# A change to a kernel

A Trainium2 kernel in Tile for eight cores. Each change is traced through the code before it is run; then its result is given, and at the end why.

## The inputs

From the reference program:

~~~python
kernel_name = 'mk_prb_d1_jaxref_r4_a5697a'
_drawn_inputs = setup_float32
def setup_float32(seed: int=0):
    np.random.seed(seed)
    _w = jnp.asarray
    def _L0_attn_setup():
        import jax, jax.numpy as jnp
        import numpy as np
        DIM = 256
        B, N = (8, 1024)
        EPS = 1e-06
        key = jax.random.key(0)
        k1, k2, k3, k4 = jax.random.split(key, 4)
        x = jax.random.normal(k1, (B, N, DIM), dtype=jnp.float32)
        s = 1.0 / np.sqrt(DIM)
        W_qkv = jax.random.uniform(k2, (3 * DIM, DIM), jnp.float32, -s, s)
        W_out = jax.random.uniform(k3, (DIM, DIM), jnp.float32, -s, s)
        b_out = jax.random.uniform(k4, (DIM,), jnp.float32, -s, s)
        return {'x': x, 'W_qkv': W_qkv, 'W_out': W_out, 'b_out': b_out}
    _L0_attn_in = _L0_attn_setup()
    def _L0_ffn_setup():
        import jax, jax.numpy as jnp
        import numpy as np
        B, T, C = (2, 128, 256)
        I = 1024
        E = 8
        K = 2
        key = jax.random.key(0)
        ks = jax.random.split(key, 8)
        s = 0.02
        return {'x': jax.random.normal(ks[0], (B, T, C), jnp.float32), 'Wr1': jax.random.normal(ks[1], (C, C // 4), jnp.float32) * s, 'br1': jnp.zeros((C // 4,), jnp.float32), 'Wr2': jax.random.normal(ks[2], (C // 4, E), jnp.float32) * s, 'br2': jnp.zeros((E,), jnp.float32), 'Ws1': jax.random.normal(ks[3], (C, I), jnp.float32) * s, 'bs1': jnp.zeros((I,), jnp.float32), 'Ws2': jax.random.normal(ks[4], (I, C), jnp.float32) * s, 'bs2': jnp.zeros((C,), jnp.float32), 'We1': jax.random.normal(ks[5], (E, C, I), jnp.float32) * s, 'be1': jnp.zeros((E, I), jnp.float32), 'We2': jax.random.normal(ks[6], (E, I, C), jnp.float32) * s, 'be2': jnp.zeros((E, C), jnp.float32)}
    _L0_ffn_in = _L0_ffn_setup()
    _d = {'L0_attn_x': _L0_attn_in['x'], 'L0_attn_W_qkv': _L0_attn_in['W_qkv'], 'L0_attn_W_out': _L0_attn_in['W_out'], 'L0_attn_b_out': _L0_attn_in['b_out'], 'L0_ffn_Wr1': _L0_ffn_in['Wr1'], 'L0_ffn_br1': _L0_ffn_in['br1'], 'L0_ffn_Wr2': _L0_ffn_in['Wr2'], 'L0_ffn_br2': _L0_ffn_in['br2'], 'L0_ffn_Ws1': _L0_ffn_in['Ws1'], 'L0_ffn_bs1': _L0_ffn_in['bs1'], 'L0_ffn_Ws2': _L0_ffn_in['Ws2'], 'L0_ffn_bs2': _L0_ffn_in['bs2'], 'L0_ffn_We1': _L0_ffn_in['We1'], 'L0_ffn_be1': _L0_ffn_in['be1'], 'L0_ffn_We2': _L0_ffn_in['We2'], 'L0_ffn_be2': _L0_ffn_in['be2']}
    _x0 = _d['L0_attn_x']
    _d['L0_attn_x'] = jax.random.normal(jax.random.fold_in(jax.random.key(0), 1), (8, 512, 256), dtype=_x0.dtype)
    del _x0
    return _d
def setup_float32(seed=0):
    import zlib
    import numpy as np
    out = dict(_drawn_inputs(seed))
    spreads = {'L0_ffn_br1': (0.0, 0.1),
     'L0_ffn_br2': (0.0, 0.1),
     'L0_ffn_bs1': (0.0, 0.1),
     'L0_ffn_bs2': (0.0, 0.1),
     'L0_ffn_be1': (0.0, 0.35),
     'L0_ffn_be2': (0.0, 0.1)}
    factors = {'L0_attn_W_qkv': 3.697, 'L0_attn_W_out': 3.624}
    for name, (base, spread) in spreads.items():
        noise = np.random.default_rng([zlib.crc32(name.encode()), seed]).standard_normal(out[name].shape)
        drawn = base * np.exp(spread * noise) if base else spread * noise
        out[name] = jnp.asarray(drawn.astype(out[name].dtype))
    for name, factor in factors.items():
        out[name] = (out[name] * factor).astype(out[name].dtype)
    return out
def setup_inputs():
    return {k: jnp.asarray(v).astype(jnp.bfloat16) for k, v in setup_float32(0).items()}
~~~

## The kernel

This version passes the check below.

~~~python
import concourse.bass as bass
from concourse import mybir
from concourse.libnrt import CoreAddress, get_dma_mask_from_physical, logical_to_physical_core_id
from concourse.masks import make_identity, make_upper_triangular
BF = mybir.dt.bfloat16
F32 = mybir.dt.float32
I32 = mybir.dt.int32
ALU = mybir.AluOpType
ACTF = mybir.ActivationFunctionType
AX = mybir.AxisListType
ET = mybir.EngineType
GROUPS = [list(range(8))]
E = 8
C2, POOL0, TS, NT = 118, 128, 32, 8
PLACES = (1, 2, 2, 1, 1, 1)
STARTS = [TS * sum(PLACES[:i]) for i in range(len(PLACES))]
SLOTS = POOL0 + TS * NT
MID = SLOTS // 2
FAR = 9000.0
def input_shard_spec():
    return {"L0_attn_x": (("core_a", "core_b", "hbm"), None, None)}
def kernel(tc, ins, outs):
    nc = tc.nc
    x = ins["L0_attn_x"]
    out = outs[0]
    mm = nc.tensor.matmul
    tr = nc.tensor.transpose
    V = nc.vector
    with (
        tc.manual_schedule(engines={ET.PE, ET.Activation, ET.DVE, ET.Pool}),
        tc.sbuf_pool(name="const", bufs=1) as cp,
        tc.sbuf_pool(name="work", bufs=4) as wp,
        tc.psum_pool(name="ph", bufs=3) as ph,
        tc.psum_pool(name="pa", bufs=1) as pa,
        tc.psum_pool(name="py", bufs=2) as py,
    ):
        xs = cp.tile([128, 4, 256], BF, name="xs")
        xv = x[0].rearrange("(t p) c -> p t c", p=128)
        nc.sync.dma_start(xs[:, 0, :], xv[:, 0, :])
        nc.scalar.dma_start(xs[:, 1, :], xv[:, 1, :])
        nc.sync.dma_start(xs[:, 2:4, :], xv[:, 2:4, :])
        wr1 = cp.tile([128, 2, 64], BF, name="wr1")
        nc.sync.dma_start(wr1[:], ins["L0_ffn_Wr1"].rearrange("(k p) j -> p k j", p=128))
        ws1 = cp.tile([128, 2, 1024], BF, name="ws1")
        nc.sync.dma_start(ws1[:], ins["L0_ffn_Ws1"].rearrange("(k p) i -> p k i", p=128))
        br1 = cp.tile([64, 1], BF, name="br1")
        nc.sync.dma_start(br1[:], ins["L0_ffn_br1"][:].unsqueeze(1))
        wr2 = cp.tile([65, 8], BF, name="wr2")
        nc.sync.dma_start(wr2[0:64, :], ins["L0_ffn_Wr2"][:, :])
        nc.sync.dma_start(wr2[64:65, :], ins["L0_ffn_br2"][:].unsqueeze(0))
        bs1 = cp.tile([128, 8], BF, name="bs1")
        nc.sync.dma_start(bs1[:], ins["L0_ffn_bs1"].rearrange("(p b) -> p b", b=8))
        wv = cp.tile([128, 2, 256], BF, name="wv")
        nc.sync.dma_start(wv[:], ins["L0_attn_W_qkv"][512:768, :].rearrange("(t p) c -> p t c", p=128))
        woT = cp.tile([128, 2, 256], BF, name="woT")
        nc.sync.dma_start_transpose(woT[:], ins["L0_attn_W_out"][:, :])
        ws2 = cp.tile([128, 8, 256], BF, name="ws2")
        nc.sync.dma_start(ws2[:], ins["L0_ffn_Ws2"].rearrange("(p b) c -> p b c", b=8))
        wqT = cp.tile([128, 2, 512], BF, name="wqT")
        nc.sync.dma_start_transpose(wqT[:], ins["L0_attn_W_qkv"][0:512, :])
        be1 = cp.tile([128, 8, 8], BF, name="be1")
        nc.sync.dma_start(be1[:], ins["L0_ffn_be1"].rearrange("e (p b) -> p e b", b=8))
        nc.scalar.preload_act_table(ACTF.Sqrt)
        warm = cp.tile([128, 512], BF, name="warm")
        V.memset(warm[:], 0.0)
        ident = cp.tile([128, 128], BF, name="ident")
        make_identity(nc, ident[:])
        utri = cp.tile([128, 128], BF, name="utri")
        make_upper_triangular(nc, utri[:], val=1.0, diag=False)
        iota8 = cp.tile([128, 8], F32, name="iota8")
        nc.gpsimd.iota(iota8[:], pattern=[[1, 8]], base=0, channel_multiplier=0, allow_small_or_imprecise_dtypes=True)
        riota = cp.tile([128, 8], F32, name="riota")
        nc.gpsimd.iota(riota[:], pattern=[[-1, 8]], base=7, channel_multiplier=0, allow_small_or_imprecise_dtypes=True)
        iota = cp.tile([128, SLOTS], BF, name="iota")
        nc.gpsimd.iota(iota[:], pattern=[[1, SLOTS]], base=1 - MID, channel_multiplier=0, allow_small_or_imprecise_dtypes=True)
        eps = cp.tile([128, 1], F32, name="eps")
        V.memset(eps[:], 1e-5)
        onesq = cp.tile([128, 128], BF, name="onesq")
        V.memset(onesq[:], 1.0)
        r1T = cp.tile([65, 512], BF, name="r1T")
        dsel = cp.tile([128, 4, SLOTS], BF, name="dsel")
        dgat = cp.tile([128, 4, SLOTS], BF, name="dgat")
        h2 = cp.tile([128, 8, 128], BF, name="h2")
        bsel = cp.tile([10, 128], BF, name="bsel")
        subv = cp.tile([128, 8], F32, name="subv")
        flov = cp.tile([128, 8], F32, name="flov")
        basev = cp.tile([128, 8], F32, name="basev")
        posv = cp.tile([128, 8], F32, name="posv")
        starts = cp.tile([128, 6], F32, name="starts")
        sizes = cp.tile([128, 6], F32, name="sizes")
        for c, (tile_, vals) in enumerate((
            (subv, [1e6, 1e6, float(C2), 0, 0, 0, 0, 0]),
            (flov, [0, 0, 0.5, 0, 0, 0, 0, 0]),
            (basev, [FAR + 1000.0, FAR + 1000.0, 0] + [float(C2)] * 5),
            (posv, [0] * 8),
            (starts, [float(v) for v in STARTS]),
            (sizes, [float(TS * v) for v in PLACES]),
        )):
            nc.gpsimd.memset(tile_[:], vals[-1])
            for i, v in enumerate(vals):
                if v != vals[-1]:
                    nc.gpsimd.memset(tile_[:, i : i + 1], v)
        b2 = cp.tile([10, 256], BF, name="b2")
        wvo = cp.tile([128, 2, 256], BF, name="wvo")
        xT = cp.tile([128, 2, 512], BF, name="xT")
        wup = py.tile([128, 2, 512], F32, name="wup", tag="y")
        for i in range(8):
            mm(wup[:, i % 2, :], warm[:, 0:128], warm[:], start=True, stop=True)
        xn = cp.tile([128, 4, 256], BF, name="xn")
        st = cp.tile([128, 4, 6], F32, name="st")
        mv = cp.tile([128, 4, 2], F32, name="mv")
        rstd = cp.tile([128, 4], F32, name="rstd")
        def stats(t):
            V.bn_stats(st[:, t, :], xs[:, t, :])
        def aggr(h):
            for t in (2 * h, 2 * h + 1):
                V.bn_aggr(mv[:, t, :], st[:, t, :])
            hv = slice(2 * h, 2 * h + 2)
            nc.scalar.activation(rstd[:, hv], mv[:, hv, 1], ACTF.Sqrt, bias=eps[:])
        def norm(h):
            hv = slice(2 * h, 2 * h + 2)
            V.reciprocal(rstd[:, hv], rstd[:, hv])
            for t in (2 * h, 2 * h + 1):
                V.tensor_scalar(xn[:, t, :], xs[:, t, :], mv[:, t, 0:1], rstd[:, t : t + 1], ALU.subtract, ALU.mult)
        def x_T(j, a, b):
            for t in range(a, b):
                for k in range(2):
                    tr(xtp[j][:, k, (t - a) * 128 : (t - a + 1) * 128], xn[:, t, k * 128 : (k + 1) * 128], ident[:])
        xtp = [ph.tile([128, 2, 128], BF, name=f"xtp{j}", tag="h") for j in range(2)]
        xtp.append(py.tile([128, 2, 256], BF, name="xtp2", tag="y"))
        stats(0)
        stats(1)
        aggr(0)
        stats(2)
        norm(0)
        x_T(0, 0, 1)
        nc.scalar.copy(xT[:, :, 0:128], xtp[0][:])
        x_T(1, 1, 2)
        stats(3)
        aggr(1)
        nc.scalar.preload_act_table(ACTF.Silu)
        V.tensor_copy(xT[:, :, 128:256], xtp[1][:])
        norm(1)
        nc.gpsimd.memset(r1T[64:65, :], 1.0)
        perm = cp.tile([1, 9], I32, name="perm")
        nc.gpsimd.memset(perm[:], 0)
        nc.gpsimd.dma_start(b2[0:8, :], ins["L0_ffn_be2"][:, :])
        nc.gpsimd.dma_start(b2[8:9, :], ins["L0_ffn_bs2"][:].unsqueeze(0))
        nc.gpsimd.dma_start(b2[9:10, :], ins["L0_attn_b_out"][:].unsqueeze(0))
        class Dense:
            def __init__(self, wa, wb, bias, last=True, rank=None):
                self.bias, self.last, self.hts, self.hps, self.yp = bias, last, {}, {}, None
                if rank is None:
                    self.w1 = lambda k, i: wa[:, k, i::8]
                    self.w2 = lambda i: wb[:, i, :]
                else:
                    self.w1 = lambda k, i: wa[:, bass.ds(rank, 1), k, i::8].squeeze(1)
                    self.w2 = lambda i: wb[:, bass.ds(rank, 1), i, :].squeeze(1)
            def fc1(self, i):
                hp = ph.tile([128, 512], F32, name="hp", tag="h")
                for k in range(2):
                    mm(hp[:], self.w1(k, i), xT[:, k, :], start=k == 0, stop=k == 1)
                self.act(i, hp[:])
            def fc1_part(self, i, a, b, hp=None):
                if a == 0:
                    self.hps[i] = ph.tile([128, 512], F32, name="hp", tag="h")[:] if hp is None else hp
                for k in range(2):
                    mm(self.hps[i][:, a:b], self.w1(k, i), xT[:, k, a:b], start=(a == 0 and k == 0), stop=k == 1, skip_group_check=True)
            def act(self, i, hp):
                h = wp.tile([128, 512], BF, name="h")
                nc.scalar.activation(h[:], hp, ACTF.Silu, bias=self.bias(i))
                self.hts[i] = h
            def fc2(self, i):
                if self.yp is None:
                    self.yp = py.tile([128, 4, 256], F32, name="yp", tag="y")
                for t in range(4):
                    mm(self.yp[:, t, :], self.hts[i][:, t * 128 : (t + 1) * 128], self.w2(i),
                       start=(i == 0 and t % 2 == 0), stop=(i == 7 and self.last), skip_group_check=True)
            def steps(self):
                out = []
                for i in range(10):
                    if i < 8:
                        out.append(lambda i=i: self.fc1(i))
                    if i >= 2:
                        out.append(lambda i=i: self.fc2(i - 2))
                return out
        acc = cp.tile([128, 4, 256], F32, name="acc")
        ob = cp.tile([128, 4, 256], BF, name="ob")
        sh = Dense(ws1, ws2, lambda i: bs1[:, i : i + 1])
        S = [lambda f=f, i=i: f(i) for f, i in (
            (sh.fc1, 4), (sh.fc1, 5), (sh.fc2, 0), (sh.fc2, 1), (sh.fc1, 6), (sh.fc2, 2), (sh.fc1, 7), (sh.fc2, 3),
            (sh.fc2, 4), (sh.fc2, 5), (sh.fc2, 6), (sh.fc2, 7))]
        pr = ph.tile([64, 512], F32, name="pr", tag="h")
        def router(a, b):
            for k in range(2):
                mm(pr[:, a:b], wr1[:, k, :], xT[:, k, a:b], start=(a == 0 and k == 0), stop=k == 1, skip_group_check=True)
        early = py.tile([128, 2, 512], F32, name="early", tag="y")
        def parts(blocks, a, b):
            for i in blocks:
                sh.fc1_part(i, a, b, early[:, i % 2, :] if i > 1 else None)
        router(0, 128)
        parts(range(4), 0, 128)
        router(128, 256)
        parts(range(2), 128, 256)
        x_T(2, 2, 4)
        parts(range(2, 4), 128, 256)
        V.tensor_copy(xT[:, :, 256:512], xtp[2][:])
        pw = pa.tile([128, 2, 256], F32, name="pw", tag="pl")
        for m in range(2):
            for k in range(2):
                mm(pw[:, m, :], wv[:, k, m * 128 : (m + 1) * 128], woT[:, k, :], start=k == 0, stop=k == 1)
        router(256, 512)
        V.memset(bsel[:], 0.0)
        V.tensor_copy(bsel[:, C2:POOL0], ident[0:10, 0:10])
        V.memset(h2[:, :, C2:POOL0], 0.0)
        V.tensor_scalar(r1T[0:64, :], pr[:], br1[:], 0.0, ALU.add, ALU.max)
        V.tensor_copy(wvo[:], pw[:])
        parts(range(4), 256, 512)
        for i in range(4):
            sh.act(i, sh.hps[i])
        pl = ph.tile([128, 4, 8], F32, name="pl", tag="h")
        for t in range(4):
            mm(pl[:, t, :], r1T[:, t * 128 : (t + 1) * 128], wr2[:], start=True, stop=True)
        lg = cp.tile([128, 4, 8], F32, name="lg")
        V.tensor_copy(lg[:], pl[:])
        mx = cp.tile([128, 4, 8], F32, name="mx")
        mi = cp.tile([128, 4, 8], mybir.dt.uint32, name="mi")
        for t in range(4):
            V.max(mx[:, t, :], lg[:, t, :])
        for t in range(4):
            V.max_index(mi[:, t, :], mx[:, t, :], lg[:, t, :])
        sm = cp.tile([128, 4, 8], F32, name="sm")
        V.tensor_tensor(sm[:], mx[:], mx[:, :, 0:1].to_broadcast([128, 4, 8]), ALU.subtract)
        mif = cp.tile([128, 4, 2], F32, name="mif")
        V.tensor_copy(mif[:], mi[:, :, 0:2])
        th = cp.tile([128, 4, 8], F32, name="th")
        nc.scalar.activation(th[:], sm[:], ACTF.Tanh, scale=0.5)
        sel = cp.tile([128, 2, 4, 8], F32, name="sel")
        iota8b = iota8[:].unsqueeze(1).to_broadcast([128, 4, 8])
        for j in range(2):
            V.tensor_tensor(sel[:, j], iota8b, mif[:, :, j : j + 1].to_broadcast([128, 4, 8]), ALU.is_equal)
        mb = cp.tile([128, 4, 8], BF, name="mb")
        V.tensor_tensor(mb[:], sel[:, 0], sel[:, 1], ALU.add)
        dn = cp.tile([128, 4, 8], F32, name="dn")
        V.tensor_scalar(dn[:], th[:], -1.0, 1.0, ALU.mult, ALU.add)
        V.reciprocal(dn[:], dn[:])
        for j in range(4):
            S[j]()
        pp = pa.tile([128, 5, 8], F32, name="pp", tag="pl")
        mm(pp[:, 0:4, :], utri[:], mb[:], start=True, stop=False, skip_group_check=True)
        for t in range(4):
            mm(pp[:, t + 1 : 5, :], onesq[:], mb[:, t : t + 1, :].to_broadcast([128, 4 - t, 8]), start=False, stop=t == 3, skip_group_check=True)
        S[4]()
        S[5]()
        S[6]()
        cnt = cp.tile([128, 5, 8], F32, name="cnt")
        V.tensor_copy(cnt[:], pp[:])
        ex = cp.tile([128, 4, 8], F32, name="ex")
        V.scalar_tensor_tensor(ex[:], th[:], 1.0, dn[:], ALU.add, ALU.mult)
        key = cp.tile([128, 8], F32, name="key")
        V.scalar_tensor_tensor(key[:], cnt[:, 4, :], 8.0, riota[:], ALU.mult, ALU.add)
        sme = cp.tile([128, 4], F32, name="sme")
        V.tensor_reduce(sme[:], ex[:], AX.X, ALU.add)
        cmp_ = cp.tile([128, 8, 8], F32, name="cmp_")
        V.tensor_tensor(cmp_[:], key[:].unsqueeze(1).to_broadcast([128, 8, 8]), key[:].unsqueeze(2).to_broadcast([128, 8, 8]), ALU.is_gt)
        V.reciprocal(sme[:], sme[:])
        rank = cp.tile([128, 8], F32, name="rank")
        V.tensor_reduce(rank[:], cmp_[:], AX.X, ALU.add)
        gd = cp.tile([128, 4], F32, name="gd")
        V.tensor_tensor(gd[:], ex[:, :, 0], ex[:, :, 1], ALU.subtract)
        R = cp.tile([128, 8, 8], F32, name="R")
        V.tensor_tensor(R[:], rank[:].unsqueeze(1).to_broadcast([128, 8, 8]), iota8[:].unsqueeze(2).to_broadcast([128, 8, 8]), ALU.is_equal)
        V.tensor_tensor(gd[:], gd[:], sme[:], ALU.mult)
        pe_ = cp.tile([1, 8, 8], F32, name="pe_")
        V.tensor_tensor(pe_[:], R[0:1], iota8[0:1].unsqueeze(1).to_broadcast([1, 8, 8]), ALU.mult)
        S[7]()
        S[8]()
        tp = cp.tile([128, 4], F32, name="tp")
        nc.scalar.activation(tp[:], gd[:], ACTF.Tanh, scale=0.25)
        nR = cp.tile([128, 8, 8], F32, name="nR")
        V.tensor_tensor(nR[:], R[:], cnt[:, 4, :].unsqueeze(1).to_broadcast([128, 8, 8]), ALU.mult)
        with nc.allow_low_precision(reason="small integers"):
            V.tensor_reduce(perm[:, 0:8], pe_[:], AX.X, ALU.add)
        _, er = nc.values_load_multi_w_load_instructions(
            perm[:, 0:3], engines=(ET.SP,), min_val=0, max_val=7,
            skip_runtime_bounds_check_because="a permutation of 0..7 built from compares")
        w1 = [cp.tile([128, 2, 1024], BF, name=f"w1_{r}") for r in range(9)]
        w2 = [cp.tile([128, 8, 256], BF, name=f"w2_{r}") for r in range(9)]
        def load(j, e, parts=(1, 2)):
            if 1 in parts:
                nc.sync.dma_start(w1[j][:], ins["L0_ffn_We1"][bass.ds(e, 1), :, :].rearrange("o (k p) i -> p (o k) i", p=128))
            if 2 in parts:
                nc.sync.dma_start(w2[j][:], ins["L0_ffn_We2"][bass.ds(e, 1), :, :].rearrange("o (p b) c -> p (o b) c", b=8))
        for r in (0, 2, 1):
            load(r, er[r])
        b1x = cp.tile([128, 8, 8, 8], F32, name="b1x")
        for r in range(E):
            nc.gpsimd.tensor_tensor(b1x[:, r], be1[:].rearrange("p e b -> p b e"), R[:, r, :].unsqueeze(1).to_broadcast([128, 8, 8]), ALU.mult)
        b1R = cp.tile([128, 8, 8], F32, name="b1R")
        nS = cp.tile([128, 8], F32, name="nS")
        V.tensor_reduce(nS[:], nR[:], AX.X, ALU.add)
        S[9]()
        exc = cp.tile([128, 8], F32, name="exc")
        V.tensor_tensor(exc[:], nS[:], subv[:], ALU.subtract)
        p12 = cp.tile([128, 2, 4], F32, name="p12")
        V.tensor_tensor(exc[:], exc[:], flov[:], ALU.max)
        V.tensor_scalar(exc[:, 3:8], exc[:, 3:8], 60.0, None, ALU.add)
        V.tensor_scalar(p12[:, 0], tp[:], 0.5, 0.5, ALU.mult, ALU.add)
        V.tensor_scalar(p12[:, 1], tp[:], -0.5, 0.5, ALU.mult, ALU.add)
        dpos = cp.tile([128, 5, 6], F32, name="dpos")
        V.tensor_tensor(dpos[:], starts[:].unsqueeze(1).to_broadcast([128, 5, 6]), exc[:, 2:7].unsqueeze(2).to_broadcast([128, 5, 6]), ALU.subtract)
        step = cp.tile([128, 5, 6], F32, name="step")
        def place(r):
            V.scalar_tensor_tensor(step[:, r - 2], dpos[:, r - 2], posv[:, r : r + 1], sizes[:], ALU.is_lt, ALU.mult,
                                   accum_out=posv[:, r + 1 : r + 2])
        wj = cp.tile([128, 2, 4, 8], F32, name="wj")
        w = cp.tile([128, 4, 8], F32, name="w")
        place(2)
        for j in range(2):
            V.tensor_tensor(wj[:, j], sel[:, j], p12[:, j].unsqueeze(2).to_broadcast([128, 4, 8]), ALU.mult)
        place(3)
        V.tensor_tensor(w[:], wj[:, 0], wj[:, 1], ALU.add)
        place(4)
        S[10]()
        S[11]()
        sc = cp.tile([128, 2, 4], F32, name="sc")
        qT = cp.tile([128, 2, 512], BF, name="qT")
        kk = cp.tile([128, 4, 256], BF, name="kk")
        for h in range(2):
            pq = ph.tile([128, 2, 256], F32, name="pq", tag="h")
            for t in range(2):
                for k in range(2):
                    mm(pq[:, t, :], xT[:, k, (2 * h + t) * 128 : (2 * h + t + 1) * 128], wqT[:, k, 256:512], start=k == 0, stop=k == 1)
            V.tensor_scalar(kk[:, 2 * h : 2 * h + 2, :], pq[:], 0.0, 1e-6, ALU.max, ALU.add)
        for m in range(2):
            pq = ph.tile([128, 512], F32, name="pq", tag="h")
            for k in range(2):
                mm(pq[:], wqT[:, k, m * 128 : (m + 1) * 128], xT[:, k, :], start=k == 0, stop=k == 1)
            V.tensor_scalar(qT[:, m, :], pq[:], 0.0, 1e-6, ALU.max, ALU.add)
        V.tensor_reduce(b1R[:], b1x[:], AX.X, ALU.add)
        xk = cp.tile([128, 2, 256], BF, name="xk")
        pk = ph.tile([128, 2, 256], F32, name="pk", tag="h")
        for m in range(2):
            for t in range(4):
                mm(pk[:, m, :], xn[:, t, m * 128 : (m + 1) * 128], kk[:, t, :], start=t == 0, stop=t == 3)
        nc.scalar.copy(xk[:], pk[:])
        ks = cp.tile([128, 2], BF, name="ks")
        pks = pa.tile([128, 2], F32, name="pks", tag="pl")
        for m in range(2):
            for t in range(4):
                mm(pks[:, m : m + 1], kk[:, t, m * 128 : (m + 1) * 128], onesq[:, 0:1], start=t == 0, stop=t == 3)
        V.tensor_copy(ks[:], pks[:])
        def shared(t):
            V.tensor_tensor(acc[:, t, :], sh.yp[:, t, :], xs[:, t, :], ALU.add)
        offb = cp.tile([128, 8], F32, name="offb")
        tt = cp.tile([1, 5, 5], F32, name="tt")
        y8 = cp.tile([128, 8, 8], F32, name="y8")
        rt = cp.tile([1, 5], F32, name="rt")
        offE = cp.tile([128, 8], F32, name="offE")
        oh = cp.tile([1, 5, 6], F32, name="oh")
        sE = cp.tile([128, 4, 8], F32, name="sE")
        sx = cp.tile([128, 2, 32], F32, name="sx")
        pexp = cp.tile([1, 5], I32, name="pexp")
        s0 = cp.tile([128, 8], F32, name="s0")
        bump = cp.tile([128, 8], F32, name="bump")
        ovr = cp.tile([1, 8], F32, name="ovr")
        some = cp.tile([1, 8], F32, name="some")
        place(5)
        shared(0)
        place(6)
        V.tensor_scalar(some[:], exc[0:1, :], 0.0, None, ALU.is_gt)
        V.tensor_tensor(tt[:], posv[0:1, 3:8].unsqueeze(1).to_broadcast([1, 5, 5]), starts[0:1, 1:6].unsqueeze(2).to_broadcast([1, 5, 5]), ALU.is_le)
        V.tensor_tensor(offb[:], posv[:], basev[:], ALU.add)
        V.tensor_reduce(rt[:], tt[:], AX.X, ALU.add)
        V.tensor_tensor(y8[:], R[:].rearrange("p r e -> p e r"), offb[:].unsqueeze(1).to_broadcast([128, 8, 8]), ALU.mult)
        V.tensor_tensor(oh[:], rt[:].unsqueeze(2).to_broadcast([1, 5, 6]), iota8[0:1, 0:6].unsqueeze(1).to_broadcast([1, 5, 6]), ALU.is_equal)
        V.tensor_reduce(offE[:], y8[:], AX.X, ALU.add)
        V.tensor_tensor(oh[:], oh[:], perm[:, 2:8].unsqueeze(1).to_broadcast([1, 5, 6]), ALU.mult)
        shared(1)
        with nc.allow_low_precision(reason="small integers"):
            V.tensor_reduce(pexp[:], oh[:], AX.X, ALU.add)
        V.tensor_tensor(sE[:], cnt[:, 0:4, :], offE[:].unsqueeze(1).to_broadcast([128, 4, 8]), ALU.add)
        shared(2)
        V.tensor_tensor(sx[:], sel[:].rearrange("p j t e -> p j (t e)"),
                        sE[:].rearrange("p t e -> p (t e)").unsqueeze(1).to_broadcast([128, 2, 32]), ALU.mult)
        shared(3)
        _, et = nc.values_load_multi_w_load_instructions(
            pexp[:], engines=(ET.SP,), min_val=0, max_val=7, skip_runtime_bounds_check_because="an expert, from compares")
        b1s = cp.tile([128, NT // 4, 1024], BF, name="b1s")
        owner = [j for j, n in enumerate(PLACES) for _ in range(n)]
        for j in range(len(PLACES)):
            e = er[2] if j == 0 else et[j - 1]
            for n in range(NT):
                if owner[n] == j:
                    nc.sync.dma_start(b1s[TS * (n % 4) : TS * (n % 4 + 1), n // 4, :],
                                      ins["L0_ffn_be1"][bass.ds(e, 1), :].to_broadcast([TS, 1024]))
            if j:
                load(2 + j, e, (1,))
        for j in range(1, len(PLACES)):
            load(2 + j, et[j - 1], (2,))
        dj = cp.tile([128, 2, 4, SLOTS], BF, name="dj")
        def dispatch():
            for t in range(4):
                for j in range(2):
                    V.tensor_scalar(dj[:, j, t, :], iota[:], sc[:, j, t : t + 1], p12[:, j, t : t + 1], ALU.is_equal, ALU.mult)
            V.tensor_tensor(dgat[:], dj[:, 0], dj[:, 1], ALU.add)
            V.tensor_scalar(dsel[:], dgat[:], 0.0, None, ALU.is_gt)
            V.tensor_copy(dgat[:, :, C2 : C2 + 8], w[:])
            V.memset(dgat[:, :, C2 + 8 : POOL0], 1.0)
        wov = cp.tile([128, 4, 6], F32, name="wov")
        def overflow_flag():
            lim = cp.tile([1, 2, 8], F32, name="lim")
            V.tensor_tensor(lim[:, 0], riota[0:1, :], ovr[:], ALU.mult)
            V.scalar_tensor_tensor(lim[:, 1], iota8[0:1, :], -1.0, ovr[:], ALU.add, ALU.mult)
            flag = cp.tile([1, 2], I32, name="flag")
            with nc.allow_low_precision(reason="small integers"):
                V.tensor_reduce(flag[:], lim[:], AX.X, ALU.max)
            V.tensor_scalar(flag[:, 0:1], flag[:, 0:1], -1, 5, ALU.mult, ALU.add)
            return flag
        def overflow_gates():
            gov = cp.tile([128, 2, 4], F32, name="gov")
            V.tensor_scalar(gov[:], sc[:], SLOTS - MID + 0.5, None, ALU.is_gt)
            V.scalar_tensor_tensor(gov[:], sc[:], FAR + 900.0 - MID, gov[:], ALU.is_lt, ALU.mult)
            V.tensor_tensor(gov[:], gov[:], p12[:], ALU.mult)
            for j in range(2):
                V.tensor_tensor(wj[:, j], sel[:, j], gov[:, j].unsqueeze(2).to_broadcast([128, 4, 8]), ALU.mult)
            wo_ = cp.tile([128, 4, 8], F32, name="wo_")
            V.tensor_tensor(wo_[:], wj[:, 0], wj[:, 1], ALU.add)
            wox = cp.tile([128, 4, 6, 8], F32, name="wox")
            for t in range(4):
                V.tensor_tensor(wox[:, t], R[:, 2:8, :], wo_[:, t, :].unsqueeze(1).to_broadcast([128, 6, 8]), ALU.mult)
            V.tensor_reduce(wov[:].rearrange("p t r -> p (t r)"), wox[:].rearrange("p t r e -> p (t r) e"), AX.X, ALU.add)
        D0 = Dense(w1[0], w2[0], lambda i: b1R[:, 0, i : i + 1])
        S = D0.steps()
        S[0]()
        S[1]()
        mo = cp.tile([128, 2, 256], BF, name="mo")
        pk = ph.tile([128, 2, 256], F32, name="pk", tag="h")
        for m in range(2):
            for k in range(2):
                mm(pk[:, m, :], xk[:, k, m * 128 : (m + 1) * 128], wvo[:, k, :], start=k == 0, stop=k == 1)
        nc.scalar.copy(mo[:], pk[:])
        pd = pa.tile([128, 4], F32, name="pd", tag="pl")
        for t in range(4):
            for k in range(2):
                mm(pd[:, t : t + 1], qT[:, k, t * 128 : (t + 1) * 128], ks[:, k : k + 1], start=k == 0, stop=k == 1)
        z = cp.tile([128, 4], F32, name="z")
        V.tensor_scalar(z[:], pd[:], 1e-6, None, ALU.add)
        wR = cp.tile([128, 4, 2], F32, name="wR")
        wx = cp.tile([128, 4, 2, 8], F32, name="wx")
        V.tensor_reduce(s0[:], sx[:].rearrange("p j (t e) -> p (j t) e", e=8), AX.X, ALU.add)
        V.tensor_tensor(ovr[:], offb[0:1, :], nS[0:1, :], ALU.add)
        V.tensor_scalar(bump[:], s0[:], C2 - 0.5, float(POOL0 - C2), ALU.is_gt, ALU.mult)
        V.scalar_tensor_tensor(ovr[:], ovr[:], SLOTS - POOL0 + C2 + 0.5, some[:], ALU.is_gt, ALU.mult)
        V.reciprocal(z[:], z[:])
        V.scalar_tensor_tensor(sc[:].rearrange("p j t -> p (j t)"), s0[:], 1.0 - MID, bump[:], ALU.add, ALU.add)
        S[2]()
        S[3]()
        S[4]()
        patt = py.tile([128, 4, 256], F32, name="patt", tag="y")
        for t in range(4):
            for k in range(2):
                mm(patt[:, t, :], qT[:, k, t * 128 : (t + 1) * 128], mo[:, k, :], start=k == 0, stop=k == 1)
        dispatch()
        for t in range(4):
            V.tensor_tensor(wx[:, t], R[:, 0:2, :], w[:, t, :].unsqueeze(1).to_broadcast([128, 2, 8]), ALU.mult)
        V.tensor_reduce(wR[:].rearrange("p t r -> p (t r)"), wx[:].rearrange("p t r e -> p (t r) e"), AX.X, ALU.add)
        for t in range(4):
            V.scalar_tensor_tensor(acc[:, t, :], patt[:, t, :], z[:, t : t + 1], acc[:, t, :], ALU.mult, ALU.add)
        for j in range(5, 11):
            S[j]()
        xg = cp.tile([128, 2, SLOTS], BF, name="xg")
        def gather(m):
            gp = ph.tile([128, SLOTS], F32, name="gp", tag="h")
            for t in range(4):
                mm(gp[:], xn[:, t, m * 128 : (m + 1) * 128], dsel[:, t, :], start=t == 0, stop=t == 3)
            V.tensor_copy(xg[:, m, :], gp[:])
        gT = cp.tile([128, SLOTS // 128, 512], BF, name="gT")
        def gates_T(c0, c1):
            gps = ph.tile([128, c1 - c0, 512], BF, name="gps", tag="h")
            for c in range(c0, c1):
                for t in range(4):
                    tr(gps[:, c - c0, t * 128 : (t + 1) * 128], dgat[:, t, c * 128 : (c + 1) * 128], ident[:])
            V.tensor_copy(gT[:, c0:c1, :], gps[:])
        ys = cp.tile([128, SLOTS // 128, 256], BF, name="ys")
        hbs = {}
        def r2_fc1(g):
            hp = ph.tile([128, 4, 128], F32, name="hp", tag="h")
            for i in range(4):
                for k in range(2):
                    mm(hp[:, i, :], w1[2][:, k, 4 * g + i :: 8], xg[:, k, 0:POOL0], start=k == 0, stop=k == 1)
            hb = wp.tile([128, 4, 128], F32, name="hb", tag="hb")
            V.tensor_tensor(hb[:], hp[:], b1R[:, 2, 4 * g : 4 * g + 4].unsqueeze(2).to_broadcast([128, 4, 128]), ALU.add)
            hbs[g] = hb
        def r2_act(g):
            nc.scalar.activation(h2[:, 4 * g : 4 * g + 4, 0:C2], hbs[g][:, :, 0:C2], ACTF.Silu)
        def r2_fc2():
            y = pa.tile([128, 256], F32, name="y2", tag="pl")
            mm(y[:], bsel[:], b2[:], start=True, stop=False)
            for i in range(8):
                mm(y[:], h2[:, i, :], w2[2][:, i, :], start=False, stop=i == 7)
            V.tensor_copy(ys[:, 0, :], y[:])
        hq = cp.tile([128, NT // 4, 1024], BF, name="hq")
        h4 = cp.tile([128, NT // 4, 8, 128], BF, name="h4")
        def sm_fc1(b, g):
            hp = ph.tile([128, 512], F32, name="hp", tag="h")
            for k in range(2):
                for n in range(4):
                    o = n * TS
                    mm(hp[o : o + TS, :], xg[:, k, POOL0 + b * 128 + o : POOL0 + b * 128 + o + TS],
                       w1[2 + owner[4 * b + n]][:, k, g * 512 : (g + 1) * 512],
                       start=k == 0, stop=k == 1, tile_position=(0, o), skip_group_check=True)
            hb = wp.tile([128, 512], F32, name="hb", tag="hb")
            V.tensor_tensor(hb[:], hp[:], b1s[:, b, g * 512 : (g + 1) * 512], ALU.add)
            hbs[b, g] = hb
        def sm_act(b, g):
            nc.scalar.activation(hq[:, b, g * 512 : (g + 1) * 512], hbs[b, g][:], ACTF.Silu)
        def sm_T(b):
            pt = ph.tile([128, 8, 128], BF, name="ptq", tag="h")
            for i in range(8):
                tr(pt[:, i, :], hq[:, b, i::8], ident[:])
            V.tensor_copy(h4[:, b], pt[:])
        def sm_fc2(b):
            y = (ph if b else pa).tile([128, 256], F32, name="y4", tag="h" if b else "pl")
            for i in range(8):
                for n in range(4):
                    o = n * TS
                    mm(y[o : o + TS, :], h4[:, b, i, o : o + TS], w2[2 + owner[4 * b + n]][:, i, :],
                       start=i == 0, stop=i == 7, tile_position=(0, o), skip_group_check=True)
            V.tensor_copy(ys[:, 1 + b, :], y[:])
        yl = {}
        hh = cp.tile([128, 2, 8, 256], BF, name="hh")
        def r1_fc1(h, i):
            hp = ph.tile([128, 256], F32, name="hp", tag="h")
            for k in range(2):
                mm(hp[:], w1[1][:, k, i::8], xT[:, k, h * 256 : (h + 1) * 256], start=k == 0, stop=k == 1)
            nc.scalar.activation(hh[:, h, i, :], hp[:], ACTF.Silu, bias=b1R[:, 1, i : i + 1])
        def r1_fc1q(q, i):
            hp = ph.tile([128, 128], F32, name="hp", tag="h")
            for k in range(2):
                mm(hp[:], w1[1][:, k, i::8], xT[:, k, q * 128 : (q + 1) * 128], start=k == 0, stop=k == 1)
            nc.scalar.activation(hh[:, 1, i, (q - 2) * 128 : (q - 1) * 128], hp[:], ACTF.Silu, bias=b1R[:, 1, i : i + 1])
        def r1_fc2(t, i):
            if i == 0:
                yl[t] = (pa if t == 2 else py).tile([128, 256], F32, name="yl", tag="pl" if t == 2 else "y")
            mm(yl[t][:], hh[:, t // 2, i, (t % 2) * 128 : (t % 2 + 1) * 128], w2[1][:, i, :], start=i == 0, stop=i == 7)
        def final(t):
            V.scalar_tensor_tensor(ob[:, t, :], yl[t][:], wR[:, t, 1:2], acc[:, t, :], ALU.mult, ALU.add)
        def into_acc(t, psum, gate):
            V.scalar_tensor_tensor(acc[:, t, :], psum, wR[:, t, gate : gate + 1], acc[:, t, :], ALU.mult, ALU.add)
        S[11]()
        gather(0)
        S[12]()
        gather(1)
        S[13]()
        gates_T(0, 2)
        r2_fc1(0)
        S[14]()
        r2_fc1(1)
        S[15]()
        gates_T(2, 3)
        r2_act(0)
        r2_act(1)
        for t in range(3):
            into_acc(t, D0.yp[:, t, :], 0)
        r1_fc1(0, 0)
        r1_fc1(0, 1)
        r2_fc2()
        into_acc(3, D0.yp[:, 3, :], 0)
        r1_fc1(0, 2)
        sm_fc1(0, 0)
        sm_fc1(0, 1)
        r1_fc1(0, 3)
        sm_act(0, 0)
        sm_act(0, 1)
        for i in range(3):
            r1_fc2(0, i)
        sm_fc1(1, 0)
        sm_fc1(1, 1)
        flag = overflow_flag()
        r1_fc1(0, 4)
        sm_act(1, 0)
        sm_act(1, 1)
        for i in range(2):
            r1_fc2(1, i)
        sm_T(0)
        r1_fc1(0, 5)
        r1_fc2(1, 2)
        r1_fc2(0, 3)
        r1_fc2(1, 3)
        r1_fc1(0, 6)
        r1_fc2(0, 4)
        r1_fc2(1, 4)
        sm_T(1)
        lo, hi = (
            nc.values_load(flag[:, j : j + 1], engines=(ET.PE, ET.Activation, ET.DVE, ET.Pool, ET.SP), min_val=0, max_val=5 + j,
                           skip_runtime_bounds_check_because="ranks from compares of 0..7")
            for j in range(2)
        )
        r1_fc1(0, 7)
        r1_fc2(0, 5)
        r1_fc2(1, 5)
        r1_fc1q(2, 0)
        r1_fc2(0, 6)
        r1_fc2(1, 6)
        r1_fc2(0, 7)
        into_acc(0, yl[0][:], 1)
        r1_fc2(1, 7)
        def past(r):
            return nc.values_load(perm[:, bass.ds(r + 2, 1)], engines=(ET.SP,), min_val=0, max_val=7,
                                  skip_runtime_bounds_check_because="a permutation of 0..7, then 0")
        load(8, past(lo))
        with tc.If(hi > 0, preferred_fallthrough_block=True):
            overflow_gates()
            with tc.For_i(lo, hi) as rr:
                dd = Dense(w1[8], w2[8], lambda i: b1R[:, 2:8, i][:, bass.ds(rr, 1)])
                for f in dd.steps():
                    f()
                for t in range(4):
                    V.scalar_tensor_tensor(acc[:, t, :], dd.yp[:, t, :], wov[:, t, bass.ds(rr, 1)], acc[:, t, :], ALU.mult, ALU.add)
                load(8, past(rr + 1))
        for i in range(1, 4):
            r1_fc1q(2, i)
        sm_fc2(0)
        into_acc(1, yl[1][:], 1)
        sm_fc2(1)
        r1_fc1q(2, 4)
        comb = {}
        def combine(t, c):
            if t % 2 == 0 and c == 0:
                comb[t] = py.tile([128, 2, 256], F32, name="comb", tag="y")
                comb[t + 1] = comb[t]
            mm(comb[t][:, t % 2, :], gT[:, c, t * 128 : (t + 1) * 128], ys[:, c, :], start=(c == 0 and t % 2 == 0), stop=c == 2,
               skip_group_check=True)
        def add(t):
            V.tensor_tensor((ob if t < 2 else acc)[:, t, :], comb[t][:, t % 2, :], acc[:, t, :], ALU.add)
        for t in range(4):
            for c in range(2):
                combine(t, c)
            if t % 2:
                for u in (t - 1, t):
                    combine(u, 2)
                for u in (t - 1, t):
                    add(u)
                r1_fc1q(2, 4 + t)
                r1_fc1q(*((2, 6) if t == 1 else (3, 0)))
        for i in range(8):
            r1_fc2(2, i)
            if i < 7:
                r1_fc1q(3, i + 1)
        final(2)
        for n in range(2):
            cs = slice(n * 128, (n + 1) * 128)
            yh = py.tile([128, 128], F32, name="yh", tag="y")
            for i in range(8):
                mm(yh[:], hh[:, 1, i, 128:256], w2[1][:, i, cs], start=i == 0, stop=i == 7)
            V.scalar_tensor_tensor(ob[:, 3, cs], yh[:], wR[:, 3, 1:2], acc[:, 3, cs], ALU.mult, ALU.add)
        every = cp.tile([128, 8, 4, 256], BF, name="every")
        outv = out.rearrange("r (t p) c -> p r t c", p=128)
        pieces = [(t, t + 1) for t in range(4)]
        with tc.collective(replica_groups=GROUPS, shared_outs=[every[:]], sems=len(pieces)) as cc:
            for arm in tc.SwitchCoreId(engines=[ET.Pool, ET.SP], n=128):
                me = arm.logical % 8
                phys = [logical_to_physical_core_id(arm.logical - me + r, arm.node_id_4) for r in range(8)]
                to = CoreAddress.from_physical(phys[0])
                mask = [get_dma_mask_from_physical(p, phys[0]) for p in phys]
                if me == 0:
                    cc.wait_entry_barrier(synchronizes=[])
                for ch, (a, b) in enumerate(pieces):
                    if me:
                        cc.remote_dma(every[:, me, a:b, :], ob[:, a:b, :], remote_sem=cc.sems[ch], pid=to.pnc,
                                      routing_id=to.rid, dma_engine_mask=mask[me])
                    else:
                        nc.gpsimd.dma_start(outv[:, 0, a, :], ob[:, a, :])
                        cc.wait_inc(cc.sems[ch], sum(bin(mk).count("1") for mk in mask[1:]), acquire=[every[:, 1:8, a:b, :]])
                        for t in range(a, b):
                            nc.sync.dma_start(outv[:, 1:8, t, :], every[:, 1:8, t, :])
~~~

## The check

Each version is built for the chip and then run in the instruction-level simulator with its race detector on. The run must end, and the outputs must be finite and agree with the reference within bounds. A version can fail by a data race, a semaphore race, a deadlock, NaN or inf, wrong values, a read of memory that it has not written, or a refusal by the build. The simulator fills memory that was never written with NaN and refuses most reads of bytes that still belong to an earlier tile. Tile gives a tile its slot at its first write; tiles of one tag take their slots in the order in which the code first writes them, while other ready work may be reordered; a deadlock over slots is found when the kernel is built.

## Change 1, to the kernel above

~~~diff
--- before.py
+++ after.py
@@ -142,7 +142,7 @@
         V.tensor_copy(xT[:, :, 128:256], xtp[1][:])
         norm(1)
         nc.gpsimd.memset(r1T[64:65, :], 1.0)
-        perm = cp.tile([1, 9], I32, name="perm")
+        perm = cp.tile([1, 10], I32, name="perm")
         nc.gpsimd.memset(perm[:], 0)
         nc.gpsimd.dma_start(b2[0:8, :], ins["L0_ffn_be2"][:, :])
         nc.gpsimd.dma_start(b2[8:9, :], ins["L0_ffn_bs2"][:].unsqueeze(0))
@@ -284,8 +284,8 @@
         _, er = nc.values_load_multi_w_load_instructions(
             perm[:, 0:3], engines=(ET.SP,), min_val=0, max_val=7,
             skip_runtime_bounds_check_because="a permutation of 0..7 built from compares")
-        w1 = [cp.tile([128, 2, 1024], BF, name=f"w1_{r}") for r in range(9)]
-        w2 = [cp.tile([128, 8, 256], BF, name=f"w2_{r}") for r in range(9)]
+        w1 = [cp.tile([128, 2, 1024], BF, name=f"w1_{r}") for r in range(10)]
+        w2 = [cp.tile([128, 8, 256], BF, name=f"w2_{r}") for r in range(10)]
         def load(j, e, parts=(1, 2)):
             if 1 in parts:
                 nc.sync.dma_start(w1[j][:], ins["L0_ffn_We1"][bass.ds(e, 1), :, :].rearrange("o (k p) i -> p (o k) i", p=128))
@@ -296,7 +296,7 @@
         b1x = cp.tile([128, 8, 8, 8], F32, name="b1x")
         for r in range(E):
             nc.gpsimd.tensor_tensor(b1x[:, r], be1[:].rearrange("p e b -> p b e"), R[:, r, :].unsqueeze(1).to_broadcast([128, 8, 8]), ALU.mult)
-        b1R = cp.tile([128, 8, 8], F32, name="b1R")
+        b1R = cp.tile([128, 9, 8], F32, name="b1R")
         nS = cp.tile([128, 8], F32, name="nS")
         V.tensor_reduce(nS[:], nR[:], AX.X, ALU.add)
         S[9]()
@@ -337,7 +337,7 @@
             for k in range(2):
                 mm(pq[:], wqT[:, k, m * 128 : (m + 1) * 128], xT[:, k, :], start=k == 0, stop=k == 1)
             V.tensor_scalar(qT[:, m, :], pq[:], 0.0, 1e-6, ALU.max, ALU.add)
-        V.tensor_reduce(b1R[:], b1x[:], AX.X, ALU.add)
+        V.tensor_reduce(b1R[:, 0:8, :], b1x[:], AX.X, ALU.add)
         xk = cp.tile([128, 2, 256], BF, name="xk")
         pk = ph.tile([128, 2, 256], F32, name="pk", tag="h")
         for m in range(2):
@@ -407,7 +407,7 @@
             V.tensor_scalar(dsel[:], dgat[:], 0.0, None, ALU.is_gt)
             V.tensor_copy(dgat[:, :, C2 : C2 + 8], w[:])
             V.memset(dgat[:, :, C2 + 8 : POOL0], 1.0)
-        wov = cp.tile([128, 4, 6], F32, name="wov")
+        wov = cp.tile([128, 4, 7], F32, name="wov")
         def overflow_flag():
             lim = cp.tile([1, 2, 8], F32, name="lim")
             V.tensor_tensor(lim[:, 0], riota[0:1, :], ovr[:], ALU.mult)
@@ -429,7 +429,8 @@
             wox = cp.tile([128, 4, 6, 8], F32, name="wox")
             for t in range(4):
                 V.tensor_tensor(wox[:, t], R[:, 2:8, :], wo_[:, t, :].unsqueeze(1).to_broadcast([128, 6, 8]), ALU.mult)
-            V.tensor_reduce(wov[:].rearrange("p t r -> p (t r)"), wox[:].rearrange("p t r e -> p (t r) e"), AX.X, ALU.add)
+            for t in range(4):
+                V.tensor_reduce(wov[:, t, 0:6], wox[:, t], AX.X, ALU.add)
         D0 = Dense(w1[0], w2[0], lambda i: b1R[:, 0, i : i + 1])
         S = D0.steps()
         S[0]()
@@ -611,14 +612,20 @@
                                   skip_runtime_bounds_check_because="a permutation of 0..7, then 0")
         load(8, past(lo))
         with tc.If(hi > 0, preferred_fallthrough_block=True):
+            load(9, past(lo + 1))
             overflow_gates()
-            with tc.For_i(lo, hi) as rr:
-                dd = Dense(w1[8], w2[8], lambda i: b1R[:, 2:8, i][:, bass.ds(rr, 1)])
+            yo = py.tile([128, 4, 256], F32, name="yo", tag="y")
+            def past_pool(rr, j):
+                dd = Dense(w1[j], w2[j], lambda i: b1R[:, 2:9, i][:, bass.ds(rr, 1)])
+                dd.yp = yo
                 for f in dd.steps():
                     f()
                 for t in range(4):
                     V.scalar_tensor_tensor(acc[:, t, :], dd.yp[:, t, :], wov[:, t, bass.ds(rr, 1)], acc[:, t, :], ALU.mult, ALU.add)
-                load(8, past(rr + 1))
+            past_pool(lo, 8)
+            with tc.For_i(lo + 1, hi) as rr:
+                past_pool(rr, 9)
+                load(9, past(rr + 1))
         for i in range(1, 4):
             r1_fc1q(2, i)
         sm_fc2(0)
~~~

### Trace

1. The hunks in order, without judgement.
 - `perm` goes from [1, 9] to [1, 10] I32.
 - `w1` and `w2` get a tenth tile each, index 9, [128, 2, 1024] and [128, 8, 256] BF.
 - `b1R` goes from 8 to 9 rank rows.
 - The reduce that fills `b1R` now writes rows 0:8.
 - `wov` goes from 6 to 7 columns.
 - The single reduce into `wov` becomes four, one per `t`, into columns 0:6.
 - Inside the `If`: a new `load(9, past(lo + 1))`; one tile `yo` in `py`, tag "y"; a peeled pass `past_pool(lo, 8)`; a loop from `lo + 1` to `hi` on weights 9.

2. Space. Two new tiles add 4096 + 4096 bytes per partition. The large groups: weights 20 × 4096 = 81920; `every` 16384; `hh` 8192; `hq`, `h4`, `b1s`, `ws1`, `ws2`, `acc` 4096 each; `dj` 6144; `dsel`, `dgat`, `gT` 3072 each; `wp` 4 × 1024 + 4 × 2048 = 12288. With the remaining tiles rounded to 32 bytes, the total is about 197000 bytes. The Trainium skill's SBUF page gives about 208 KiB usable, or 212992 bytes. About 16000 bytes remain. Space closes.

3. What `lo` and `hi` mean. `lim[:, 0]` is (7 - r)·ovr, whose maximum is 7 - first, so `flag[0]` = 5 - (7 - first) = first - 2. `lim[:, 1]` is (r - 1)·ovr, whose maximum is last - 1. The range lo..hi-1 is thus the overflowing ranks less 2. `some` is 1 only for ranks 2 to 7, so lo is 0..5 and hi at most 6. With no overflow, hi = 0 and the `If` is skipped.

4. Is the branch likely to run? `exc[:, 3:8]` has 60 added, so each of ranks 3 to 6 asks `place` for 60 more slots than its count. With counts near 40, posv[3] = 32, starts below 132 give posv[4] = 160, and starts below 260 give posv[5] = 256. Rank 5 then gives 256 + 118 + n > 374.5 for any n ≥ 1. The branch can plausibly run with lo = 3 and hi = 6, so it must be traced as live.

5. Trips, for lo = 3 and hi = 6. `load(8, past(lo))` reads `perm[5]`, the expert of rank 5. `load(9, past(lo + 1))` reads `perm[6]`, rank 6. `past_pool(3, 8)` uses bias row 3 of `b1R[:, 2:9]`, which is rank 5, and `wov` column 3, also rank 5. The loop's first trip, rr = 4, uses weights 9 = rank 6, bias row 6 and `wov` column 4. Its end loads `perm[4 + 1 + 2]` = `perm[7]`. The last trip, rr = 5, uses rank 7 and column 5, then loads `perm[8]`, which the memset made 0. Every rank is used once with its own weights.

6. Bounds. The largest `lo` is 5, so `past(lo + 1)` indexes `perm[8]`. If a builder takes rr as high as 6, from `lo + 1`, `past(rr + 1)` indexes `perm[9]`, inside width 10. `wov` column 6 and `b1R` row 2 + 6 = 8 also exist. Static extents close.

7. Does anything read the unwritten column 6 of `wov` or row 8 of `b1R`? Neither is written: the reduces fill 0:6 and 0:8. The peeled pass reads at most column 5. The loop reads rr < hi ≤ 6, so at most column 5 and row 7. The case lo + 1 = hi makes an empty range, which the former loop never had inside the `If`. A top-tested loop runs no trip. If the loop ran one anyway, rr = hi; for hi < 6 the column holds a written gate of a rank that did not overflow, and only hi = 6 with lo = 5 would reach the unwritten column. The printed range form excludes that trip; how the loop's entry is tested is not printed.

8. The split reduce. `wov[:, t, 0:6]` is [128, 6] and `wox[:, t]` is [128, 6, 8], reduced over the innermost dimension by VectorE in SBUF. The result equals the former flattened one, and the column stride of 7 matters to nobody else, since readers index `wov[:, t, ...]`. The `b1R` reduce also has matching shapes, [128, 8, 8] from `b1x`.

9. PSUM slots of tag "y", two of them, each 4 KiB. Could holding `yo` over the whole loop starve something? Before the `If`, `yl[0]` and `yl[1]` hold both. `into_acc(0, yl[0][:], 1)` stands before the `If`, freeing one. `yl[1]` is read only after the `If`, by `into_acc(1, yl[1][:], 1)`, so it keeps its slot. `yo` takes the one freed by `yl[0]`, first written by `fc2(0)` of the peeled pass. Inside the loop `dd.yp = yo` stops `fc2` from asking for another. After the `If`, `comb[0]` can take `yo`'s slot once its reads finish. One slot suffices throughout, as no "y" tile inside the branch waits for `yl[1]`.

10. Banks. `yo` spans 4096 bytes, two banks: t = 0, 1 in the first, t = 2, 3 in the second. Each pass starts with `start=(i == 0 and t % 2 == 0)`. The PSUM page says `first_mm` clears the bits of the whole bank over the quadrants written, so t = 1 and t = 3 overwrite at i = 0 and later blocks add. The previous pass's totals are not carried into the next.

11. Reuse of `yo` between passes: can PE overwrite it while VectorE still reads? The reads are `V.scalar_tensor_tensor(acc[:, t, :], dd.yp[:, t, :], ...)`, and the next pass's first write is `fc2(0)` into the same tile. This is a write-after-read on one tracked tile. Tile generates that wait, and the loop's back edge is a full barrier by default. The chain also keeps `acc` in VectorE order with a tracked dependency.

12. Weights 9. The first write is `load(9, past(lo + 1))`, on SP, ahead of the loop; the reads are the loop's matmuls. The rewrite at the trip's end, `load(9, past(rr + 1))`, follows those reads on the same tile. Both are tracked dependencies, and the next trip's matmuls depend on that load. `w1[8]` is written once, before the branch, and read only by the peeled pass. The SP value loads read `perm`, finished by its reduce long before.

13. Other pools in the branch. `fc1` takes "h" in `ph`, three slots; each is read by its Silu before the next need. `hts` in `wp` has four slots, and `steps` keeps at most three alive. The peeled pass adds no simultaneous holder. `bass.ds(rr, 1)` with `rr = lo` is usable on ScalarE and VectorE, because `lo` is loaded for PE, Activation, DVE, Pool and SP.

14. Weighing. The riskiest new accesses are the shared `yo` across passes and the padded column and row. The first closes on the tracked tile dependency and on `into_acc(0, ...)` freeing a slot before the branch. The second closes on `tc.For_i(lo + 1, hi)` with hi ≤ 6. What remains is the empty-range entry and the builder's acceptance of `lo + 1` as a start, neither pointing to a failure in the printed lines. The forecast is a pass.

Verdict before the run: it passes the check (chance of passing: 80 in 100).

### Result

The version passed the check.

## Why change 1 passed

A near version deadlocked:

~~~text
concourse.bass_interp.DeadlockException: Deadlock detected!
Tile yp_971 (needed by I-933, BassTileConditionalBlock from kernel.py::614) is waiting for a slot of tag 'y' of pool 'py' (bufs=2); only 1 of that tag's slots is held (by yl_863), but this control-flow block can't start until as many are free as its body uses.
If the tiles on a line above must be live at the same time, raise bufs= for their tag or give some of them another tag.
Core 0, ins I-1138, InstMatmult from kernel.py::542 deadlocked waiting for instruction I-1013, InstMatmult from kernel.py::162 to start in instruction I-1138
[cut]
~~~

From that version to this one:

~~~diff
--- before.py
+++ after.py
@@ -615,6 +615,8 @@
             load(9, past(lo + 1))
             overflow_gates()
+            yo = py.tile([128, 4, 256], F32, name="yo", tag="y")
             def past_pool(rr, j):
                 dd = Dense(w1[j], w2[j], lambda i: b1R[:, 2:9, i][:, bass.ds(rr, 1)])
+                dd.yp = yo
                 for f in dd.steps():
                     f()
~~~

The place most likely to break is tag "y" of `py`, which has `bufs=2`. `yl[1]` is written by `r1_fc2(1, i)` before `tc.If(hi > 0, ...)` and released only after it, by `into_acc(1, yl[1][:], 1)`. `into_acc(0, yl[0][:], 1)` stands before the `If` and frees the other slot, so exactly one is left for the branch.

The near version lacked `yo` and `dd.yp = yo`. Each `Dense` then reached `self.yp = py.tile(...)` in `fc2`: one `yp` for the peeled pass and one for the loop pass, two slots in one body. The message states the rule: the control-flow block "can't start until as many are free as its body uses". It names only `yl_863` as holder, likely `yl[1]`. Two needed plus one held exceeds two, and the release of that one stands behind the block, so nothing can move.

`yo = py.tile(..., tag="y")` with `dd.yp = yo` brings the body down to one slot. Sharing it is sound by the code and the Trainium skill's PSUM page: `start=(i == 0 and t % 2 == 0)` clears the written-bits, not the data, of each of the two banks at the start of a pass, so block 0 overwrites the earlier totals, and the `acc` reads of `yo` are tracked before the next pass writes it.

On a chip. No chip run of this version is shown, and a pass in the simulator leaves that open.

The trace in hindsight. Step 9 decided it: it found `yl[1]` alive across the `If`, one slot freed by `into_acc(0, ...)`, and one `yo` for both passes. It spoke of the slot as taken at the first write; the message adds that the block as a whole waits for its slots, which leads to the same count of one.

The pass settles that the builder accepts `lo + 1` as a loop start, and that the space of step 2 fits. Step 4's "counts near 40" was a guess, and no printed line shows whether the branch ran or with which `lo` and `hi`. The empty range of step 7, with `lo + 1 = hi`, therefore remains not run as far as the print shows.

To carry over. When a loop pass is peeled inside an `If`, count the slots of each tag that the whole block needs, at most `bufs`, and add the tiles not used in the block that stay alive across it until a read ordered after it; the sum must fit `bufs`.
